# Cross-attention phase: the row-maximum transpose moves to an attention-value PSUM bank, and the normalise, project and residual steps are rescheduled on TensorE and VectorE

A Trainium2 kernel in raw Bass, reviewed for correctness before it was run.

## The reference

~~~python
import numpy as np
import jax
import jax.numpy as jnp
def _softmax(x, axis=-1):
    return jax.nn.softmax(x, axis=axis)
def _gelu(x):
    return jax.nn.gelu(x, approximate=True)
def _silu(x):
    return jax.nn.silu(x)
def _sigmoid(x):
    return jax.nn.sigmoid(x)
def _layernorm(x, axis=-1, eps=1e-05):
    m = jnp.mean(x, axis=axis, keepdims=True)
    v = jnp.var(x, axis=axis, keepdims=True)
    return (x - m) / jnp.sqrt(v + eps)
def _scatter_add(tgt, idx, src, axis=0):
    return tgt.at[idx].add(src)
def _segment_sum(src, seg, n):
    return jax.ops.segment_sum(src, seg, n)
kernel_name = 'mk_decoder_preln_d1_seqx_r8_fc4bb7'
def setup_inputs(seed: int=0):
    np.random.seed(seed)
    _w = jnp.asarray
    def _rec_inputs():
        import jax
        import jax.numpy as jnp
        _rk = jax.random.key(seed)
        x = 0.0002417 + 0.9998 * jax.random.normal(jax.random.fold_in(_rk, 1), (32, 128, 128), jnp.float32)
        _lenS = 128 - jax.random.randint(jax.random.fold_in(_rk, 7), (32,), 0, max(1, 128 // 4) + 1, jnp.int32)
        _lenS2 = 77 - jax.random.randint(jax.random.fold_in(_rk, 8), (32,), 0, max(1, 77 // 4) + 1, jnp.int32)
        _ctx_1024P = jax.random.normal(jax.random.fold_in(_rk, 11), (32, 16, 128), jnp.float32)
        _ctx_1024c = jax.random.dirichlet(jax.random.fold_in(_rk, 511), 0.3 * jnp.ones((16,), jnp.float32), (32, 77))
        _ctx_1024t = jnp.einsum('bsk,bkd->bsd', _ctx_1024c, _ctx_1024P)
        _ctx_1024t = _ctx_1024t * jax.lax.rsqrt(jnp.mean(jnp.square(_ctx_1024t)) + 1e-12) * 0.953939
        ctx_1024 = 7.22013e-05 + 1.00017 * (_ctx_1024t + 0.3 * jax.random.normal(jax.random.fold_in(_rk, 611), (32, 77, 128), jnp.float32))
        return (x, ctx_1024)
    x, ctx_1024 = _rec_inputs()
    def _L0_attn_setup():
        import jax, jax.numpy as jnp
        import numpy as np
        FEATS = 128
        HEAD = 16
        HEAD_DIM = FEATS // HEAD
        EPS = 1e-12
        def _l2norm(t):
            n = jnp.sqrt(jnp.sum(t * t, axis=-1, keepdims=True))
            return t / jnp.maximum(n, EPS)
        key = jax.random.key(seed)
        ks = jax.random.split(key, 10)
        s = 0.02
        inp = {'x': jax.random.normal(ks[0], (4, 256, FEATS), dtype=jnp.float32), 'Wq': jax.random.normal(ks[1], (FEATS, FEATS), dtype=jnp.float32) * s, 'bq': jnp.zeros((FEATS,), dtype=jnp.float32), 'Wk': jax.random.normal(ks[2], (FEATS, FEATS), dtype=jnp.float32) * s, 'bk': jnp.zeros((FEATS,), dtype=jnp.float32), 'Wv': jax.random.normal(ks[3], (FEATS, FEATS), dtype=jnp.float32) * s, 'bv': jnp.zeros((FEATS,), dtype=jnp.float32), 'Wo': jax.random.normal(ks[4], (FEATS, FEATS), dtype=jnp.float32) * s, 'bo': jnp.zeros((FEATS,), dtype=jnp.float32), 'm': jnp.full((HEAD,), 0.5, dtype=jnp.float32)}
        return inp
    _L0_attn_all = _L0_attn_setup()
    _L0_attn_in = {k: v for k, v in _L0_attn_all.items() if k in ('Wq', 'bq', 'Wk', 'bk', 'Wv', 'bv', 'Wo', 'bo', 'm')}
    del _L0_attn_all
    def _L0_xattn_setup():
        import jax, jax.numpy as jnp
        import numpy as np
        EMBED = 128
        HEADS = 16
        HEAD_DIM = EMBED // HEADS
        EXP_DIM = 2 * HEAD_DIM
        def _feature_map(x, fm_w, fm_b):
            z = jnp.einsum('nshd,ed->nshe', x, fm_w) + fm_b
            return jnp.concatenate([jnp.exp(z), jnp.exp(-z)], axis=-1)
        key = jax.random.key(seed)
        ks = jax.random.split(key, 7)
        N, S = (4, 256)
        values = jax.random.normal(ks[0], (N, S, EMBED), dtype=jnp.float32)
        keys_ = jax.random.normal(ks[1], (N, S, EMBED), dtype=jnp.float32)
        query = jax.random.normal(ks[2], (N, S, EMBED), dtype=jnp.float32)
        fm_w = jnp.eye(HEAD_DIM, dtype=jnp.float32) + 0.02 * jax.random.normal(ks[3], (HEAD_DIM, HEAD_DIM), dtype=jnp.float32)
        fm_b = 0.02 * jax.random.normal(ks[4], (HEAD_DIM,), dtype=jnp.float32)
        fc_w = jax.random.normal(ks[5], (EMBED, HEADS * EXP_DIM), dtype=jnp.float32) * (1.0 / np.sqrt(HEADS * EXP_DIM))
        fc_b = jnp.zeros((EMBED,), dtype=jnp.float32)
        return {'values': values, 'keys': keys_, 'query': query, 'fm_w': fm_w, 'fm_b': fm_b, 'fc_w': fc_w, 'fc_b': fc_b}
    _L0_xattn_all = _L0_xattn_setup()
    _L0_xattn_in = {k: v for k, v in _L0_xattn_all.items() if k in ('fm_w', 'fm_b', 'fc_w', 'fc_b')}
    del _L0_xattn_all
    def _L0_ffn_setup():
        import jax, jax.numpy as jnp
        import numpy as np
        B, S, H = (2, 256, 128)
        N, F, SF, K = (16, 128, 512, 1)
        key = jax.random.key(seed)
        ks = jax.random.split(key, 7)
        std = 0.02
        return {'hidden_states': jax.random.normal(ks[0], (B, S, H), dtype=jnp.float32), 'router_w': jax.random.normal(ks[1], (N, H), dtype=jnp.float32) * std, 'gate_up_proj': jax.random.normal(ks[2], (N, H, 2 * F), dtype=jnp.float32) * std, 'down_proj': jax.random.normal(ks[3], (N, F, H), dtype=jnp.float32) * std, 'shared_gate_w': jax.random.normal(ks[4], (SF, H), dtype=jnp.float32) * std, 'shared_up_w': jax.random.normal(ks[5], (SF, H), dtype=jnp.float32) * std, 'shared_down_w': jax.random.normal(ks[6], (H, SF), dtype=jnp.float32) * std}
    _L0_ffn_all = _L0_ffn_setup()
    _L0_ffn_in = {k: v for k, v in _L0_ffn_all.items() if k in ('router_w', 'gate_up_proj', 'down_proj', 'shared_gate_w', 'shared_up_w', 'shared_down_w')}
    del _L0_ffn_all
    return {'x': x, 'ctx_1024': ctx_1024, 'L0_attn_Wq': _L0_attn_in['Wq'], 'L0_attn_bq': _L0_attn_in['bq'], 'L0_attn_Wk': _L0_attn_in['Wk'], 'L0_attn_bk': _L0_attn_in['bk'], 'L0_attn_Wv': _L0_attn_in['Wv'], 'L0_attn_bv': _L0_attn_in['bv'], 'L0_attn_Wo': _L0_attn_in['Wo'], 'L0_attn_bo': _L0_attn_in['bo'], 'L0_attn_m': _L0_attn_in['m'], 'L0_xattn_fm_w': _L0_xattn_in['fm_w'], 'L0_xattn_fm_b': _L0_xattn_in['fm_b'], 'L0_xattn_fc_w': _L0_xattn_in['fc_w'], 'L0_xattn_fc_b': _L0_xattn_in['fc_b'], 'L0_ffn_router_w': _L0_ffn_in['router_w'], 'L0_ffn_gate_up_proj': _L0_ffn_in['gate_up_proj'], 'L0_ffn_down_proj': _L0_ffn_in['down_proj'], 'L0_ffn_shared_gate_w': _L0_ffn_in['shared_gate_w'], 'L0_ffn_shared_up_w': _L0_ffn_in['shared_up_w'], 'L0_ffn_shared_down_w': _L0_ffn_in['shared_down_w']}
def reference(x, ctx_1024, L0_attn_Wq, L0_attn_bq, L0_attn_Wk, L0_attn_bk, L0_attn_Wv, L0_attn_bv, L0_attn_Wo, L0_attn_bo, L0_attn_m, L0_xattn_fm_w, L0_xattn_fm_b, L0_xattn_fc_w, L0_xattn_fc_b, L0_ffn_router_w, L0_ffn_gate_up_proj, L0_ffn_down_proj, L0_ffn_shared_gate_w, L0_ffn_shared_up_w, L0_ffn_shared_down_w):
    import jax
    import jax.numpy as jnp
    def _L0_attn_ref(x, Wq, bq, Wk, bk, Wv, bv, Wo, bo, m):
        import jax, jax.numpy as jnp
        import numpy as np
        FEATS = 128
        HEAD = 16
        HEAD_DIM = FEATS // HEAD
        EPS = 1e-12
        def _l2norm(t):
            n = jnp.sqrt(jnp.sum(t * t, axis=-1, keepdims=True))
            return t / jnp.maximum(n, EPS)
        b, n, f = x.shape
        def proj(W, bias):
            y = x @ W + bias
            return y.reshape(b, n, HEAD, HEAD_DIM).transpose(0, 2, 1, 3)
        q = _l2norm(proj(Wq, bq))
        k = _l2norm(proj(Wk, bk))
        v = proj(Wv, bv)
        sim = jnp.einsum('bhid,bhjd->bhij', q, k)
        sigma_m = jax.nn.sigmoid(m).reshape(1, HEAD, 1, 1)
        scaling = jnp.asarray(n, dtype=x.dtype) ** sigma_m
        attn = sim / scaling
        out = jnp.einsum('bhij,bhjd->bhid', attn, v)
        out = out.transpose(0, 2, 1, 3).reshape(b, n, f)
        return out @ Wo + bo
    def _L0_xattn_ref(values, keys, query, fm_w, fm_b, fc_w, fc_b):
        import jax, jax.numpy as jnp
        import numpy as np
        EMBED = 128
        HEADS = 16
        HEAD_DIM = EMBED // HEADS
        EXP_DIM = 2 * HEAD_DIM
        def _feature_map(x, fm_w, fm_b):
            z = jnp.einsum('nshd,ed->nshe', x, fm_w) + fm_b
            return jnp.concatenate([jnp.exp(z), jnp.exp(-z)], axis=-1)
        N, S, _ = query.shape
        v = values.reshape(N, -1, HEADS, HEAD_DIM)
        k = keys.reshape(N, -1, HEADS, HEAD_DIM)
        q = query.reshape(N, -1, HEADS, HEAD_DIM)
        v, k, q = (_feature_map(x, fm_w, fm_b) for x in (v, k, q))
        scores = jnp.einsum('nqhd,nkhd->nhqk', q, k) / jnp.sqrt(jnp.float32(EMBED))
        attn = jax.nn.softmax(scores, axis=-1)
        out = jnp.einsum('nhql,nlhd->nqhd', attn, v)
        out = out.reshape(N, S, HEADS * EXP_DIM)
        return out @ fc_w.T + fc_b
    def _L0_ffn_ref(hidden_states, router_w, gate_up_proj, down_proj, shared_gate_w, shared_up_w, shared_down_w):
        import jax, jax.numpy as jnp
        import numpy as np
        B, S, H = (2, 256, 128)
        N, F, SF, K = (16, 128, 512, 1)
        b, s, h = hidden_states.shape
        hidden = hidden_states.reshape(-1, h)
        t = hidden.shape[0]
        logits = hidden @ router_w.T
        top_vals, top_idx = jax.lax.top_k(logits, K)
        scores = jnp.full_like(logits, -jnp.inf)
        scores = scores.at[jnp.arange(t)[:, None], top_idx].set(top_vals)
        scores = jax.nn.sigmoid(scores.astype(jnp.float32)).astype(hidden.dtype)
        routed_in = hidden[None, :, :] * scores.T[:, :, None]
        gate_up = jnp.einsum('nth,nhf->ntf', routed_in, gate_up_proj)
        gate, up = jnp.split(gate_up, 2, axis=-1)
        routed_out = jnp.einsum('ntf,nfh->nth', up * jax.nn.silu(gate), down_proj)
        expert_sum = routed_out.sum(axis=0)
        shared = jax.nn.silu(hidden @ shared_gate_w.T) * (hidden @ shared_up_w.T) @ shared_down_w.T
        return (shared + expert_sum).reshape(b, s, h)
    x = x + _L0_attn_ref(_layernorm(x, axis=-1), L0_attn_Wq, L0_attn_bq, L0_attn_Wk, L0_attn_bk, L0_attn_Wv, L0_attn_bv, L0_attn_Wo, L0_attn_bo, L0_attn_m)
    x = x + _L0_xattn_ref(ctx_1024, ctx_1024, _layernorm(x, axis=-1), L0_xattn_fm_w, L0_xattn_fm_b, L0_xattn_fc_w, L0_xattn_fc_b)
    x = x + _L0_ffn_ref(_layernorm(x, axis=-1), L0_ffn_router_w, L0_ffn_gate_up_proj, L0_ffn_down_proj, L0_ffn_shared_gate_w, L0_ffn_shared_up_w, L0_ffn_shared_down_w)
    return x
_drawn_inputs = setup_inputs
def setup_inputs(seed=0):
    import zlib
    import numpy as np
    out = dict(_drawn_inputs(seed))
    spreads = {'L0_attn_bq': (0.0, 0.742),
     'L0_attn_bk': (0.0, 0.4),
     'L0_attn_bv': (0.0, 0.411),
     'L0_attn_bo': (0.0, 0.1),
     'L0_attn_m': (0.5, 0.6),
     'L0_xattn_fc_b': (0.0, 0.8)}
    factors = {'L0_attn_Wk': 3.65,
     'L0_attn_Wv': 4.106,
     'L0_ffn_router_w': 8.0,
     'L0_ffn_gate_up_proj': 8.0,
     'L0_ffn_down_proj': 8.0,
     'L0_ffn_shared_gate_w': 8.0,
     'L0_ffn_shared_up_w': 8.0,
     'L0_ffn_shared_down_w': 8.0}
    for name, (base, spread) in spreads.items():
        noise = np.random.default_rng([zlib.crc32(name.encode()), seed]).standard_normal(out[name].shape)
        drawn = base * np.exp(spread * noise) if base else spread * noise
        out[name] = jnp.asarray(drawn.astype(out[name].dtype))
    for name, factor in factors.items():
        out[name] = (out[name] * factor).astype(out[name].dtype)
    return out
~~~

## The kernel before

This version passed the check below.

Parts that the change does not touch are left out, as marked.

~~~python
import math
from contextlib import ExitStack
import concourse.bass as bass
from concourse import mybir
ALU = mybir.AluOpType
ACT = mybir.ActivationFunctionType
AX = mybir.AxisListType
F32 = mybir.dt.float32
BF16 = mybir.dt.bfloat16
I32 = mybir.dt.int32
U32 = mybir.dt.uint32
P = 128
HEADS, HD = 16, 8
EX = 2 * HD
HALF = HEADS // 2
LN_EPS, L2_EPS = 1e-5, 1e-12
PARTS = 3
Q_PART = (0, 0, 0, 1, 1, 2)
K_PART = (0, 1, 2, 0, 1, 0)
Q_PART = (0, 0, 0, 1, 1, 2)
K_PART = (0, 1, 2, 0, 1, 0)
ROWS = len(Q_PART) * EX
SHIFT_ROWS = ROWS + PARTS
def decoder_layer(nc, t, out):
    B, S, D = t["x"].shape
    KEYS = t["ctx_1024"].shape[1]
    EXPERTS, _, FF3 = t["expert_w"].shape
    FF = FF3 // 3
    SF = t["shared_gateT"].shape[1]
    CH = SF // P
    TOK = B * S
    JP = 4
    NG = B // JP
    GT = JP * S
    JK = JP * KEYS
    JA = 2
    NA = B // JA
    NBUF = 4
    AHEAD = 4
    RING = 8
    TILES = TOK // P + EXPERTS
    SLOTS = TILES * P
    ROW = D + 4
    assert S == D == P and FF == P and HEADS * HD == D and GT == 512
    SCORE_SCALE = float(D) ** -0.5
    UNITS = ((0, 6), (6, 11), (11, 16))
    FIRST_PACK = (("ident", P), ("wqkv", 3 * D), ("bqkv", 3 * D), ("bo", D))
    SECOND_PACK = (("headmask", P), ("wo", D), ("fcb", D), ("signs", 2 * P), ("map_w", 2 * P), ("map_b", 1), ("signcol", 1),
                   ("before", P), ("expert_no", EXPERTS), ("tile_no", TILES), ("token_no", B))
    with ExitStack() as ctx:
        def sb(name, shape, dt=F32):
            return ctx.enter_context(nc.sbuf_tensor(name, shape, dt))
        def arena(name, size):
            start = nc.sbuf_base
            ctx.enter_context(nc.sbuf_tensor(name, [P, size // 4], F32))
# ... lines 56 to 67 left out
        def sem(name):
            return ctx.enter_context(nc.semaphore(name))
        bank = [ctx.enter_context(nc.psum_tensor(f"bank{i}", [P, 512], F32)) for i in range(8)]
        qparts = nc.dram_tensor("qparts", (NG, PARTS, EX, HEADS, GT), BF16).ap()
        kparts = nc.dram_tensor("kparts", (NG, PARTS, EX, HEADS, JK), BF16).ap()
        sorted_in = nc.dram_tensor("sorted_in", (SLOTS, ROW), F32).ap()
        routed = nc.dram_tensor("routed", (TOK + SLOTS, D), F32).ap()
# ... lines 75 to 111 left out
        for n in ("const_in", "weights_in", "filled", "scale_in", "map_ready", "esc", "esc_dve",
# ... lines 113 to 115 left out
                  "qres", "qmid", "qlo", "ctxTp", "ctxT", "zkp", "kf", "khi", "kres", "kmid", "klo", "vp", "v_ready",
                  "ap", "amax", "mhi", "mres", "mmid", "mlo", "mTp", "mT", "bp", "expd", "avp", "avs",
                  "ones_rows", "ones_in", "set", "tavp", "rden", "avn", "t2p", "t2", "fcp", "x2", "stat3", "mean3",
                  "xb2", "std3", "xn3", "h_kept", "hTp", "hT", "lgp", "lgT", "lgtp", "lg", "r_step", "oh", "rankp",
                  "escore", "sc_ready", "pos", "rows", "scat", "etile", "gup", "silu", "act", "downp", "x3", "tTp",
# ... lines 121 to 134 left out
        def is_first(g):
            return isinstance(g, int) and g == 0
        def wait_on_copy(v, semaphore, value):
            v.wait_ge(semaphore, value)
            v.tensor_copy(carrier[:], eps[:])
        LATE = [(fcw, "fc_wT"), (rw, "router_wT"), (sg, "shared_gateT"), (su, "shared_upT"), (sd, "shared_downT")]
# ... lines 141 to 194 left out
        def loop1(eng, step, after_first=None):
# ... lines 196 to 202 left out
            for i in range(-3, 0):
                at(0, i)
                if i == -3 and after_first is not None:
                    after_first(eng)
            with eng.Fori(0, NG // 2 - 2) as g2:
# ... lines 208 to 213 left out
        def dve_phase1(v):
            def statistics(g, k, stat, mean):
                for j in range(JP):
                    i = v.bn_stats(ln_stats[k][:, j], x_of(g, j))
# ... lines 218 to 228 left out
            def step(first, front, middle, back):
                if first:
                    g, par, g2 = first
                    v.wait_ge(x_in[par], g2 * 16 + 16)
                    statistics(g, 0, "stat1", "mean1")
                if middle:
                    g, par, _ = middle
# ... lines 236 to 244 left out
                if back:
# ... lines 246 to 250 left out
                    wait_on_copy(v, s["x1"], g + 1)
                    statistics(g, 1, "stat2", "mean2")
                    scale_and_bias(g, 1, "std2", "rstd2", "bias2")
                if front:
# ... lines 255 to 266 left out
        def act_phase1(a):
# ... lines 268 to 275 left out
            def step(first, front, middle, back):
# ... lines 277 to 280 left out
                if front:
                    g, par, _ = front
                    a.wait_ge(s["xT1p"], g + 1)
                    a.copy(xnT[par][:], bank[0][:]).then_inc(s["xT1"], 1)
                if first:
                    deviation(first[0], 0, "mean1", "std1")
# ... lines 287 to 296 left out
                if middle:
                    g = middle[0]
                    a.wait_ge(s["qTp"], g + 1)
                    a.copy(qT[:], bank[5][:]).then_inc(s["qT1"], 1)
                if back:
                    g = back[0]
                    a.wait_ge(s["xT2p"], g + 1)
                    a.copy(xT[:, bass.ds(g * GT, GT)], bank[7][:]).then_inc(s["xT2"], 1)
                if middle:
                    g = middle[0]
                    a.wait_ge(s["mwp"], g + 1)
                    a.copy(mw[:], bank[6][:]).then_inc(s["mw1"], 1)
            a.wait_ge(s["set"], 1)
            loop1(a, step)
# ... lines 311 to 445 left out
                if not first:
                    pe.wait_ge(s["v_ready"], g * 2)
                for hf in range(2):
                    for j in range(JP):
                        i = pe.transpose(bank[5 + j // 2][0:KEYS, (j % 2) * 2 * P + hf * P:(j % 2) * 2 * P + (hf + 1) * P],
                                         kf[par][hf][:, j * KEYS:(j + 1) * KEYS], ident[:])
                i.then_inc(s["vp"], 1)
            pe.wait_ge(s["xT2"], NG)
            loop2(pe, body)
        def act_phase2(a):
            def features(g, par, g2, hf, z, f, part, zp, f_done, hi_done, lo, sent):
                a.wait_ge(s[zp], g * 2 + (hf + 1))
                if not (isinstance(g, int) and g < 2):
                    a.wait_ge(s[lo], g * 2 + (hf - 3))
                i = a.activation(f, z, ACT.Exp, bias=map_b[:, hf:hf + 1])
                if f_done is not None:
                    i.then_inc(s[f_done], 1)
                if not (isinstance(g, int) and g < 2):
                    a.wait_ge(sent, g2 * 16)
                a.activation(part[:, 0], z, ACT.Exp, bias=map_b[:, hf:hf + 1]).then_inc(s[hi_done], 1)
            def body(g, par, g2):
                a.wait_ge(s["ctxTp"], g + 1)
                a.copy(ctxT[:], bank[0][:, 0:JK]).then_inc(s["ctxT"], 1)
                for hf in range(2):
                    features(g, par, g2, hf, bank[1 + hf][:, 0:JK], kf[par][hf], kpart[par][hf],
                             "zkp", "kf", "khi", "klo", k_sent[par][hf])
                for hf in range(2):
                    features(g, par, g2, hf, bank[3 + hf][:], qf[par][hf], qpart[par][hf],
                             "zqp", None, "qhi", "qlo", q_sent[par][hf])
                a.wait_ge(s["vp"], g + 1)
                for jj in range(2):
                    a.copy(vals[:, bass.ds(g * JP + 2 * jj, 2), :, 0:EX],
                           bank[5 + jj][0:KEYS].rearrange("p (j e h) -> p j h e", j=2, e=EX)).then_inc(s["v_ready"], 1)
            a.wait_ge(s["map_ready"], 2)
            loop2(a, body)
        def dve_phase2(v):
            def body(g, par, g2):
                if not is_first(g):
                    v.wait_ge(s["qlo"], g * 2)
                for hf in range(2):
                    v.wait_ge(s["qhi"], g * 2 + (hf + 1))
                    v.tensor_tensor(res_q[hf][:], qf[par][hf], qpart[par][hf][:, 0], ALU.subtract).then_inc(s["qres"], 1)
                for hf in range(2):
                    v.wait_ge(s["qres"], g * 2 + (hf + 1))
                    v.tensor_copy(qpart[par][hf][:, 1], res_q[hf][:]).then_inc(s["qmid"], 1)
                for hf in range(2):
                    v.wait_ge(s["qmid"], g * 2 + (hf + 1))
                    v.tensor_tensor(qpart[par][hf][:, 2], res_q[hf][:], qpart[par][hf][:, 1], ALU.subtract).then_inc(s["qlo"], 1)
            loop2(v, body)
        def pool_phase2(p):
            def body(g, par, g2):
                if not is_first(g):
                    p.wait_ge(s["klo"], g * 2)
                for hf in range(2):
                    p.wait_ge(s["khi"], g * 2 + (hf + 1))
                    p.tensor_tensor(res_k[hf][:], kf[par][hf], kpart[par][hf][:, 0], ALU.subtract).then_inc(s["kres"], 1)
                for hf in range(2):
                    p.wait_ge(s["kres"], g * 2 + (hf + 1))
                    p.tensor_tensor(kpart[par][hf][:, 1], res_k[hf][:], eps_p[:].broadcast_to([P, JK]), ALU.add).then_inc(s["kmid"], 1)
                for hf in range(2):
                    p.wait_ge(s["kmid"], g * 2 + (hf + 1))
                    p.tensor_tensor(kpart[par][hf][:, 2], res_k[hf][:], kpart[par][hf][:, 1], ALU.subtract).then_inc(s["klo"], 1)
            loop2(p, body)
        late = arena("late", 72704)
        sb3 = late()
        stage = [sb3, sb3, early()]
        qst = [place(f"qst{i}", [SHIFT_ROWS, HEADS, GT], BF16) for i, place in enumerate(stage)]
        kst = [place(f"kst{i}", [SHIFT_ROWS, HEADS, JK], BF16) for i, place in enumerate(stage)]
        qst.append(nc.alloc_sbuf_tensor_at("qst3", [SHIFT_ROWS, HEADS, GT], BF16, offset=xT_at))
        kst.append(nc.alloc_sbuf_tensor_at("kst3", [SHIFT_ROWS, HEADS, JK], BF16, offset=qkv_at))
        PROBS = 6
        mx = sb3("mx", [P, JA, HEADS])
        mres = sb3("mres_s", [P, JA, HEADS])
        mpart = sb3("mpart", [P, JA, PARTS + 1, HEADS], BF16)
        mT = [sb3(f"mT{i}", [P, S], BF16) for i in range(2)]
        prob = [sb3(f"prob{i}", [KEYS, 4, S]) for i in range(PROBS)]
        avs = sb3("avs_s", [P, 512])
        rden = sb3("rden_s", [P, HEADS])
        avn = sb3("avn_s", [P, HEADS, EX])
        avnT = sb3("avnT", [P, 2 * P])
        LOADS = 16 * (len(Q_PART) + len(K_PART))
        HALF_LOADS = LOADS // 2
        def home(g, j):
            return g // 2 % NBUF, (g % 2) * JA + j
        def loads(g):
            return (g // 2 - 1) * HALF_LOADS
        def shifts(g):
            return (g // 2 + 1) * (16 * JA)
        def load(eng, group, i):
            r = group % NBUF
            landed = early_in[group] if group < 2 else parts_in[i % 2]
            eng.dma_start(qst[r][i:ROWS:len(Q_PART)], qparts[group, Q_PART[i]]).then_inc(landed, 16)
            eng.dma_start(kst[r][i:ROWS:len(K_PART)], kparts[group, K_PART[i]]).then_inc(landed, 16)
        def ones(sp, k):
            sp.dma_start(kst[k][ROWS:SHIFT_ROWS].rearrange("r h k -> r (h k)").bitcast(I32), t["ones"]).then_inc(s["ones_in"], 16)
        def sp_phase3(sp):
            for g in range(NA):
                if g == 1:
                    all_sent(sp, NG // 2)
                    sp.wait_ge(s["vp"], NG)
                    sp.wait_ge(s["ones_in"], 32)
                    for k in range(2, NBUF):
                        ones(sp, k)
                sp.wait_ge(s["mT"], g + 1)
                for j in range(JA):
                    at = j * (PARTS + 1) * HEADS
                    r, c = home(g, j)
                    sp.dma_start(qst[r][ROWS:SHIFT_ROWS, :, c * S:(c + 1) * S], mT[g % 2][at:at + PARTS * HEADS]).then_inc(m_in[g % 2], 16)
        AV_BANK = (4, 5)
        FC, MT = slice(2 * P, 3 * P), slice(3 * P, 3 * P + S // 2)
        STEPS = 4 * B
        def pe_phase3(pe):
            def scores(b, u):
                r, c = home(b // JA, b % JA)
                h0, h1 = UNITS[u]
                n = b * len(UNITS) + u
                if u == 0 and b % JP == 0 and b < 2 * JP:
                    pe.wait_ge(early_in[b // JP], LOADS)
                if u == 0 and b % JP == 0 and b >= 2 * JP:
                    for k in range(2):
                        pe.wait_ge(parts_in[k], loads(b // JA))
                if n >= 2:
                    pe.wait_ge(s["amax"], n - 1)
                for h in range(h0, h1):
                    i = pe.matmul(bank[n % 2][:, (h - h0) * KEYS:(h - h0 + 1) * KEYS],
                                  qst[r][0:ROWS, h, c * S:(c + 1) * S], kst[r][0:ROWS, h, c * KEYS:(c + 1) * KEYS],
                                  start=True, stop=True)
                i.then_inc(s["ap"], 1)
            def turn_shift(g):
                pe.wait_ge(s["mlo"], g + 1)
                if g > 0:
                    pe.wait_ge(s["mT"], g)
                b = g * JA + JA - AHEAD
                if b >= 3:
                    pe.wait_ge(s["x2"], b - 2)
                pe.transpose(bank[7][:, MT].bitcast(BF16), mpart[:].rearrange("p j a h -> p (j a h)"),
                             ident_b[:]).then_inc(s["mTp"], 1)
            def shifted(n):
                b, u = n // 4, n % 4
                g = b // JA
                r, t = home(g, b % JA)
                if u == 0 and b % JA == 0:
                    if g == 4:
                        pe.wait_ge(s["ones_in"], 64)
                    pe.wait_ge(m_in[g % 2], shifts(g))
                if n >= 2:
                    pe.wait_ge(s["expd"], n - 1)
                for c in range(4):
                    h = 4 * u + c
                    i = pe.matmul(bank[2 + n % 2][0:KEYS, c * S:(c + 1) * S],
                                  kst[r][0:SHIFT_ROWS, h, t * KEYS:(t + 1) * KEYS],
                                  qst[r][0:SHIFT_ROWS, h, t * S:(t + 1) * S], start=True, stop=True)
                i.then_inc(s["bp"], 1)
            def attend(n):
                b, u = n // 4, n % 4
                pe.wait_ge(s["expd"], n + 1)
                if u == 0 and b >= 2:
                    pe.wait_ge(s["avs"], b - 1)
                for c in range(4):
                    i = pe.matmul(bank[AV_BANK[b % 2]][32 * c:32 * c + EX + 1, u * P:(u + 1) * P],
                                  vals[:, b, 4 * u + c], prob[n % PROBS][:, c], start=True, stop=True)
                i.then_inc(s["avp"], 1)
            def turn_values(b):
                pe.wait_ge(s["avs"], b + 1)
                if b > 0:
                    pe.wait_ge(s["avn"], b)
                for u in range(4):
                    i = pe.transpose(bank[6][:, u * P:(u + 1) * P], avs[:, u * P:(u + 1) * P], ident[:])
                i.then_inc(s["tavp"], 1)
            def turn_back(b):
                pe.wait_ge(s["avn"], b + 1)
                if b > 0:
                    pe.wait_ge(s["x2"], b)
                pe.wait_ge(s["mT"], min((b + 2 + AHEAD) // JA, NA))
                for k in range(2):
                    i = pe.transpose(bank[7][:, k * P:(k + 1) * P], avn[:, k * HALF:(k + 1) * HALF].rearrange("p h e -> p (h e)"), ident[:])
                i.then_inc(s["t2p"], 1)
            def project(b):
                pe.wait_ge(s["t2"], b + 1)
                for k in range(2):
                    i = pe.matmul(bank[7][:, FC], avnT[:, k * P:(k + 1) * P], fcw[:, k], start=(k == 0), stop=(k == 1))
                i.then_inc(s["fcp"], 1)
            pe.wait_ge(s["ones_in"], 32)
            pe.wait_ge(s["weights_in"], 16 * len(LATE))
            pe.wait_ge(s["v_ready"], 2 * NG)
            for b in range(AHEAD):
                for u in range(len(UNITS)):
                    scores(b, u)
                if b >= JA and b % JA == 0:
                    turn_shift(b // JA - 1)
            for _ in range(5):
                pe.matmul(bank[AV_BANK[0]][:, 0:2 * P], ident[:], fcw[:].rearrange("p k f -> p (k f)"), start=True, stop=True)
            for n in range(STEPS):
                b, u = n // 4, n % 4
                shifted(n)
                if u == 1 and b >= 1:
                    for k in range(4):
                        attend(4 * (b - 1) + k)
                if u != 1 and b + AHEAD < B:
                    scores(b + AHEAD, (0, None, 1, 2)[u])
                if u == 0 and b % JA == 0 and (b + AHEAD) // JA - 1 < NA:
                    turn_shift((b + AHEAD) // JA - 1)
                if u == 2 and b >= 2:
                    turn_back(b - 2)
                if u == 3 and b >= 1:
                    turn_values(b - 1)
                if u == 3 and b >= 2:
                    project(b - 2)
            for k in range(4):
                attend(4 * (B - 1) + k)
            turn_back(B - 2)
            project(B - 2)
            turn_values(B - 1)
            turn_back(B - 1)
            project(B - 1)
        def dve_phase3(v):
            def maxima(b, u):
                h0, h1 = UNITS[u]
                n = b * len(UNITS) + u
                v.wait_ge(s["ap"], n + 1)
                v.tensor_reduce(mx[:, b % JA, h0:h1], bank[n % 2][:, 0:(h1 - h0) * KEYS].rearrange("p (h k) -> p h k", k=KEYS),
                                AX.X, ALU.max, negate=True).then_inc(s["amax"], 1)
            def parts(g):
                v.wait_ge(s["amax"], (g + 1) * (3 * JA))
                if g > 0:
                    v.wait_ge(s["mTp"], g)
                v.tensor_copy(mpart[:, :, 0], mx[:]).then_inc(s["mhi"], 1)
                v.wait_ge(s["mhi"], g + 1)
                v.tensor_tensor(mres[:], mx[:], mpart[:, :, 0], ALU.subtract).then_inc(s["mres"], 1)
                v.wait_ge(s["mres"], g + 1)
                v.tensor_copy(mpart[:, :, 1], mres[:]).then_inc(s["mmid"], 1)
                v.wait_ge(s["mmid"], g + 1)
                v.tensor_tensor(mpart[:, :, 2], mres[:], mpart[:, :, 1], ALU.subtract).then_inc(s["mlo"], 1)
            def divide(b):
                v.wait_ge(s["tavp"], b + 1)
                if b > 0:
                    v.wait_ge(s["x2"], b)
                av = bank[6][:].rearrange("p (h w) -> p h w", w=32)
                v.reciprocal(rden[:], av[:, :, EX:EX + 1].rearrange("p h o -> p (h o)")).then_inc(s["rden"], 1)
                v.wait_ge(s["rden"], b + 1)
                if b > 0:
                    v.wait_ge(s["t2p"], b)
                v.tensor_tensor(avn[:], av[:, :, 0:EX], rden[:].rearrange("p (h o) -> p h o", o=1).broadcast_to([P, HEADS, EX]),
                                ALU.mult).then_inc(s["avn"], 1)
            def add_attention(b):
                v.wait_ge(s["xb2"], b + 1)
                v.wait_ge(s["fcp"], b + 1)
                v.tensor_tensor(xs[:, b], bank[7][:, FC], xs[:, b], ALU.add).then_inc(s["x2"], 1)
            def statistics(b):
                v.bn_stats(stats3[:, b], xs[:, b]).then_inc(s["stat3"], 1)
            v.wait_ge(s["ones_rows"], 1)
            for b in range(AHEAD):
                for u in range(len(UNITS)):
                    maxima(b, u)
                if b % JA == JA - 1:
                    parts(b // JA)
            for b in range(B):
                for u in range(len(UNITS)):
                    if b + AHEAD < B:
                        maxima(b + AHEAD, u)
                if b % JA == JA - 1 and b + AHEAD < B:
                    parts((b + AHEAD) // JA)
                if b >= 2:
                    add_attention(b - 2)
                if b >= 1:
                    divide(b - 1)
                if b >= 2:
                    statistics(b - 2)
            add_attention(B - 2)
            divide(B - 1)
            statistics(B - 2)
            add_attention(B - 1)
            wait_on_copy(v, s["x2"], B)
            statistics(B - 1)
        def act_phase3(a):
            def copy_shift(g):
                a.wait_ge(s["mTp"], g + 1)
                if g >= 2:
                    a.wait_ge(m_in[g % 2], shifts(g - 2))
                a.copy(mT[g % 2][:], bank[7][:, MT].bitcast(BF16)).then_inc(s["mT"], 1)
            def exponentials(n):
                a.wait_ge(s["bp"], n + 1)
                if n >= PROBS:
                    a.wait_ge(s["avp"], n - PROBS + 1)
                a.activation(prob[n % PROBS][:].rearrange("p c t -> p (c t)"), bank[2 + n % 2][0:KEYS], ACT.Exp,
                             scale=SCORE_SCALE).then_inc(s["expd"], 1)
            def copy_values(b):
                a.wait_ge(s["avp"], 4 * b + 4)
                if b > 0:
                    a.wait_ge(s["tavp"], b)
                a.copy(avs[:], bank[AV_BANK[b % 2]][:]).then_inc(s["avs"], 1)
            def copy_back(b):
                a.wait_ge(s["t2p"], b + 1)
                if b > 0:
                    a.wait_ge(s["fcp"], b)
                a.copy(avnT[:], bank[7][:, 0:2 * P]).then_inc(s["t2"], 1)
            for g in range(AHEAD // JA - 1):
                copy_shift(g)
            for n in range(STEPS):
                b, u = n // 4, n % 4
                exponentials(n)
                if u == 0 and b % JA == 0 and (b + AHEAD) // JA - 1 < NA:
                    copy_shift((b + AHEAD) // JA - 1)
                if u == 1 and b >= 1:
                    copy_values(b - 1)
                if u == 2 and b >= 2:
                    copy_back(b - 2)
            copy_values(B - 1)
            copy_back(B - 2)
            copy_back(B - 1)
        def pool_phase3(p):
            def add_bias(b):
                p.tensor_tensor(xs[:, b], xs[:, b], fcb[:], ALU.add).then_inc(s["xb2"], 1)
            p.wait_ge(s["xn2"], NG)
            for b in range(JA):
                add_bias(b)
            all_sent(p, NG // 2)
            p.wait_ge(s["vp"], NG)
            for group in range(2, NG):
                if group >= NBUF:
                    p.wait_ge(s["bp"], (group - NBUF + 1) * (4 * JP))
                for i in range(len(Q_PART)):
                    if group > 2 or i >= 2:
                        p.wait_ge(parts_in[i % 2], (group - 2) * HALF_LOADS + 32 * (i // 2))
                    load(p, group, i)
                    if i < JP:
                        add_bias((group - 2) * JP + JA + i)
            for b in range((NG - 2) * JP + JA, B):
                add_bias(b)
        sb4 = late()
        N_LG = B * EXPERTS
        h_rows = sb4("h_rows", [P, B, ROW])
        lgT = [sb4(f"lgT{i}", [EXPERTS, GT]) for i in range(2)]
        lg = sb4("lg_s", [P, N_LG])
        best = sb4("best", [P, B])
        wrk = sb4("wrk", [P, N_LG])
        low = sb4("low", [P, B])
        oh = sb4("oh_s", [P, N_LG])
        oh_b = sb4("oh_b", [P, N_LG], BF16)
        tot = sb4("tot", [P, N_LG])
        cum = sb4("cum", [P, N_LG])
        onesf = sb4("onesf", [P, N_LG])
        cnt = sb4("cnt", [P, EXPERTS])
        cnt_i = sb4("cnt_i", [P, EXPERTS], I32)
        tiles_f = sb4("tiles_f", [P, EXPERTS])
        tile_end = sb4("tile_end", [P, EXPERTS])
        adj = sb4("adj", [P, EXPERTS])
        esc = sb4("esc_s", [P, B])
        score = sb4("score_s", [P, B])
        posf = sb4("posf", [P, B])
        pos = sb4("pos_s", [P, B], I32)
        owner_w = sb4("owner_w", [P, TILES, EXPERTS])
        owner_f = sb4("owner_f", [P, TILES])
        owner = sb4("owner", [P, TILES], I32)
        s_g = [sb4(f"s_g{i}", [P, GT]) for i in range(2)]
        act = [sb4(f"act{i}", [P, GT]) for i in range(CH)]
        sb5 = early()
        t_row = [sb5(f"t_row{i}", [P, ROW]) for i in range(RING)]
        t_w = [sb5(f"t_w{i}", [P, FF3]) for i in range(RING)]
        t_hT = [sb5(f"t_hT{i}", [P, P]) for i in range(2)]
        t_sg = [sb5(f"t_sg{i}", [P, P]) for i in range(2)]
        t_act = [sb5(f"t_act{i}", [P, P]) for i in range(2)]
        t_no = [sb5(f"t_no{i}", [P, 1], I32) for i in range(RING)]
        t_y = [sb5(f"t_y{i}", [P, D]) for i in range(RING)]
        y_back = [sb4(f"y_back{i}", [P, 2 * JP, D]) for i in range(NG // 2)]
        def bc(ap, n):
            return ap.rearrange("p (m o) -> p m o", o=1).broadcast_to([P, ap.shape[1], n])
        def rep(ap, n):
            return ap.rearrange("p (o m) -> p o m", o=1).broadcast_to([P, n, ap.shape[1]])
        def dve_phase4(v):
            def step(i):
                steps[0] += 1
                i.then_inc(s["r_step"], 1)
                v.wait_ge(s["r_step"], steps[0])
            steps = [0]
            def gated(g, c):
                v.wait_ge(s["silu"], g * CH + (c + 1))
                v.tensor_tensor(act[c][:], bank[BK_UP[c % 2]][:], s_g[c % 2][:], ALU.mult).then_inc(s["act"], 1)
            def add_down(g, par):
                v.wait_ge(s["downp"], g + 1)
                x_g = seqs(xs, g).rearrange("p j f -> p (j f)")
                v.tensor_tensor(x_g, bank[BK_DOWN[par]][:], x_g, ALU.add).then_inc(s["x3"], 1)
            v.wait_ge(s["stat3"], B)
            for b in range(B):
                i = v.bn_aggr(mv[:, b], stats3[:, b])
            i.then_inc(s["mean3"], 1)
            v.wait_ge(s["std3"], 1)
            step(v.reciprocal(rstd[:], std[:]))
            for g in range(NG):
                if g >= 2:
# ... lines 836 to 850 left out
            step(v.scalar_tensor_tensor(out=wrk3, in0=wrk3, scalar=-float(EXPERTS), in1=rep(expert_no[:], B),
                                        op0=ALU.mult, op1=ALU.add))
            step(v.tensor_reduce(low[:], wrk3, AX.X, ALU.min))
            step(v.tensor_tensor(oh3, wrk3, bc(low[:], EXPERTS), ALU.is_equal))
            v.tensor_copy(oh_b[:], oh[:]).then_inc(s["oh"], 1)
# ... lines 856 to 886 left out
            step(v.tensor_reduce(owner_f[:], owner_w[:], AX.X, ALU.add))
            step(v.tensor_scalar(owner_f[:], owner_f[:], float(EXPERTS - 1), None, ALU.min))
            v.tensor_copy(owner[:], owner_f[:]).then_inc(s["etile"], 1)
            for c in range(1, CH):
# ... lines 891 to 916 left out
            def body(n, r, k):
# ... lines 918 to 920 left out
                if mixed(n, 2) is not None:
                    mixed_gated(mixed(n, 2))
                if mixed(n, 5) is not None and mixed(n, 5) % CH == CH - 1:
                    mixed_add(ALONE + mixed(n, 5) // CH)
            mul(0, 0)
# ... lines 926 to 932 left out
        BK_GATE, BK_UP, BK_DOWN = (0, 1), (2, 7), (3, 4)
        BK_LOGITS, BK_LG = (2, 5), 6
        BK_RANK, BK_COUNT = 5, 6
        SCALED = -(-B // (2 * CH - 1))
        ALONE = NG - 2
        PACE = TILES // ((NG - ALONE) * CH)
        MIX_GATE, MIX_UP, MIX_DOWN = 6, 7, 5
        TILE_TURN, TILE_DOWN = 0, (1, 4)
# ... lines 941 to 953 left out
        def act_phase4(a):
            a.wait_ge(s["mean3"], 1)
            a.activation(std[:], mv[:, :, 1], ACT.Sqrt, bias=eps[:]).then_inc(s["std3"], 1)
            for i in range(NG + 1):
                if i < NG:
                    a.wait_ge(s["hTp"], i + 1)
                    a.copy(xT[:, i * GT:(i + 1) * GT], bank[i % 2][:]).then_inc(s["hT"], 1)
                if i >= 1:
                    a.wait_ge(s["lgp"], i)
                    if i >= 3:
                        a.wait_ge(s["lgtp"], i - 2)
                    a.copy(lgT[(i - 1) % 2][:], bank[BK_LOGITS[i % 2]][0:EXPERTS]).then_inc(s["lgT"], 1)
            a.wait_ge(s["lg"], 1)
            a.activation(score[:], esc[:], ACT.Exp, scale=-1.0).then_inc(s["escore"], 1)
            def shared(g, par):
                for c in range(CH):
                    a.wait_ge(s["gup"], g * CH + (c + 1))
                    if not (is_first(g) and c < 2):
                        a.wait_ge(s["act"], g * CH + (c - 1))
                    a.activation(s_g[c % 2][:], bank[BK_GATE[c % 2]][:], ACT.Silu).then_inc(s["silu"], 1)
                    if isinstance(g, int):
                        n = g * CH + c
                        if n == 1:
                            a.wait_ge(s["sc_ready"], 1)
                            a.wait_ge(s["h_kept"], NG)
                        for b in range(max(n - 1, 0) * SCALED, min(n * SCALED, B)):
                            a.activation(h_rows[:, b, 0:D], h_rows[:, b, 0:D], ACT.Copy, scale=posf[:, b:b + 1]).then_inc(s["rows"], 1)
            loop_shared(a, shared)
            def turned(n, r):
                a.wait_ge(s["tTp"], n + 1)
                a.copy(t_hT[r % 2][:], bank[TILE_TURN][:, 0:P]).then_inc(s["tT"], 1)
            def gated(n, r):
                a.wait_ge(s["tgup"], n + 1)
# ... lines 987 to 991 left out
            def body(n, r, k):
# ... lines 993 to 996 left out
                if mixed(n, 2) is not None:
                    mixed_silu(mixed(n, 2))
                if n >= 2 and not last_tile(n, RING - 2):
                    load_rows(n + (RING - 2), (r + RING - 2) % RING)
            def load_rows(n, r):
# ... lines 1002 to 1011 left out
        def pool_phase4(p):
            p.wait_ge(s["x2"], B)
            p.memset(h_rows[:, :, D:ROW], 0.0).then_inc(s["rows"], 1)
            p.wait_ge(s["rows"], 1)
# ... lines 1016 to 1030 left out
        def pe_phase4(pe):
# ... lines 1032 to 1048 left out
            def down(g, par, c):
                pe.wait_ge(s["act"], g * CH + (c + 1))
                for j in range(JP):
                    i = pe.matmul(bank[BK_DOWN[par]][:, j * D:(j + 1) * D], act[c][:, j * P:(j + 1) * P], sd[:, c],
                                  start=(c == 0 and j == 0), stop=(c == CH - 1), skip_group_check=True)
                if c == CH - 1:
                    i.then_inc(s["downp"], 1)
            def shared(g, par):
                first = is_first(g)
                for c in range(CH):
                    if not (first and c < 2):
                        pe.wait_ge(s["act"], g * CH + (c - 1))
                    pe.matmul(bank[BK_GATE[c % 2]][:], sg[:, c * P:(c + 1) * P], xT[:, bass.ds(g * GT, GT)], start=True, stop=True)
# ... lines 1062 to 1065 left out
                    elif not first:
                        down(g - 1, 1 - par, CH - 1)
                    if first and c == 1:
                        pe.wait_ge(s["oh"], 1)
                        pe.matmul(bank[BK_RANK][:], before[:], oh_b[:], start=True, stop=True)
# ... lines 1071 to 1081 left out
            def mixed_down(m):
# ... lines 1083 to 1086 left out
                for j in range(JP):
                    i = pe.matmul(bank[MIX_DOWN][:, j * D:(j + 1) * D], act[c][:, j * P:(j + 1) * P], sd[:, c],
                                  start=(c == 0 and j == 0), stop=(c == CH - 1), skip_group_check=True)
                if c == CH - 1:
                    i.then_inc(s["downp"], 1)
# ... lines 1092 to 1154 left out
        def pool_fill(p):
            p.memset(eps_p[:], 0.0)
            p.memset(mpart[:], 0.0).then_inc(s["ones_rows"], 1)
        block = ctx.enter_context(nc.Block())
        @block.sync
# ... lines 1160 to 1193 left out
def kernel(**inputs):
# ... lines 1195 to 1198 left out
    B, S, D = x.shape
# ... lines 1200 to 1215 left out
    def number_rows(row):
        return np.tile(np.asarray(row, dtype=f32), (P, 1))
# ... lines 1218 to 1220 left out
    fm_w = np.tile(np.repeat(np.asarray(inputs["L0_xattn_fm_w"]).T, HEADS, axis=1), (HEADS, 2))
# ... lines 1222 to 1234 left out
    for name, a in arrays.items():
        a = np.ascontiguousarray(a)
        feed[f"in_{name}"] = a
        t[name] = nc.dram_tensor(f"in_{name}", a.shape, mybir.dt.from_np(a.dtype), kind="ExternalInput").ap()
    out = nc.dram_tensor("out_x", (B, S, D), F32, kind="ExternalOutput").ap()
# ... lines 1240 to 1243 left out
~~~

## The change

The transposed row maxima used to share bank 7 with the turn-back and output projection, so each `turn_shift` from `turn_shift(3)` on had to wait for a residual add and each `turn_back` for a ScalarE copy. The change puts this transpose in `MT_BANK = AV_BANK[0]`, in the window after one even batch's values have been copied out and before the next even batch writes there. `turn_values` and `project` move to the start of a later batch on TensorE. VectorE runs `divide`, `add_attention` and `statistics` after the first maxima of a batch, so the long dependency chain has more slack.

~~~diff
--- before.py
+++ after.py
@@ -552,8 +552,9 @@
                     r, c = home(g, j)
                     sp.dma_start(qst[r][ROWS:SHIFT_ROWS, :, c * S:(c + 1) * S], mT[g % 2][at:at + PARTS * HEADS]).then_inc(m_in[g % 2], 16)
         AV_BANK = (4, 5)
         FC, MT = slice(2 * P, 3 * P), slice(3 * P, 3 * P + S // 2)
+        MT_BANK = AV_BANK[0]
         STEPS = 4 * B
         def pe_phase3(pe):
             def scores(b, u):
                 r, c = home(b // JA, b % JA)
@@ -574,12 +575,9 @@
             def turn_shift(g):
                 pe.wait_ge(s["mlo"], g + 1)
                 if g > 0:
                     pe.wait_ge(s["mT"], g)
-                b = g * JA + JA - AHEAD
-                if b >= 3:
-                    pe.wait_ge(s["x2"], b - 2)
-                pe.transpose(bank[7][:, MT].bitcast(BF16), mpart[:].rearrange("p j a h -> p (j a h)"),
+                pe.transpose(bank[MT_BANK][:, MT].bitcast(BF16), mpart[:].rearrange("p j a h -> p (j a h)"),
                              ident_b[:]).then_inc(s["mTp"], 1)
             def shifted(n):
                 b, u = n // 4, n % 4
                 g = b // JA
@@ -600,8 +598,10 @@
                 b, u = n // 4, n % 4
                 pe.wait_ge(s["expd"], n + 1)
                 if u == 0 and b >= 2:
                     pe.wait_ge(s["avs"], b - 1)
+                if u == 0 and b % JA == 0:
+                    pe.wait_ge(s["mT"], min((b + AHEAD) // JA, NA))
                 for c in range(4):
                     i = pe.matmul(bank[AV_BANK[b % 2]][32 * c:32 * c + EX + 1, u * P:(u + 1) * P],
                                   vals[:, b, 4 * u + c], prob[n % PROBS][:, c], start=True, stop=True)
                 i.then_inc(s["avp"], 1)
@@ -615,9 +615,8 @@
             def turn_back(b):
                 pe.wait_ge(s["avn"], b + 1)
                 if b > 0:
                     pe.wait_ge(s["x2"], b)
-                pe.wait_ge(s["mT"], min((b + 2 + AHEAD) // JA, NA))
                 for k in range(2):
                     i = pe.transpose(bank[7][:, k * P:(k + 1) * P], avn[:, k * HALF:(k + 1) * HALF].rearrange("p h e -> p (h e)"), ident[:])
                 i.then_inc(s["t2p"], 1)
             def project(b):
@@ -642,16 +641,18 @@
                     for k in range(4):
                         attend(4 * (b - 1) + k)
                 if u != 1 and b + AHEAD < B:
                     scores(b + AHEAD, (0, None, 1, 2)[u])
+                if u == 0 and b >= 2:
+                    turn_values(b - 2)
+                if u == 0 and b >= 3:
+                    project(b - 3)
                 if u == 0 and b % JA == 0 and (b + AHEAD) // JA - 1 < NA:
                     turn_shift((b + AHEAD) // JA - 1)
                 if u == 2 and b >= 2:
                     turn_back(b - 2)
-                if u == 3 and b >= 1:
-                    turn_values(b - 1)
-                if u == 3 and b >= 2:
-                    project(b - 2)
+            turn_values(B - 2)
+            project(B - 3)
             for k in range(4):
                 attend(4 * (B - 1) + k)
             turn_back(B - 2)
             project(B - 2)
@@ -702,16 +703,18 @@
             for b in range(B):
                 for u in range(len(UNITS)):
                     if b + AHEAD < B:
                         maxima(b + AHEAD, u)
+                    if u == 0 and b >= 2:
+                        divide(b - 2)
+                    if u == 0 and b >= 3:
+                        add_attention(b - 3)
+                        statistics(b - 3)
                 if b % JA == JA - 1 and b + AHEAD < B:
                     parts((b + AHEAD) // JA)
-                if b >= 2:
-                    add_attention(b - 2)
-                if b >= 1:
-                    divide(b - 1)
-                if b >= 2:
-                    statistics(b - 2)
+            divide(B - 2)
+            add_attention(B - 3)
+            statistics(B - 3)
             add_attention(B - 2)
             divide(B - 1)
             statistics(B - 2)
             add_attention(B - 1)
@@ -721,9 +724,9 @@
             def copy_shift(g):
                 a.wait_ge(s["mTp"], g + 1)
                 if g >= 2:
                     a.wait_ge(m_in[g % 2], shifts(g - 2))
-                a.copy(mT[g % 2][:], bank[7][:, MT].bitcast(BF16)).then_inc(s["mT"], 1)
+                a.copy(mT[g % 2][:], bank[MT_BANK][:, MT].bitcast(BF16)).then_inc(s["mT"], 1)
             def exponentials(n):
                 a.wait_ge(s["bp"], n + 1)
                 if n >= PROBS:
                     a.wait_ge(s["avp"], n - PROBS + 1)
~~~

## The check

The check is the build for the chip, then a run in the instruction-level simulator with its race detector on. The run must end, and the outputs must be finite and agree with the reference within bounds. The ways it can end:

A. it passes
B. a data race: two accesses to the same memory (SBUF, PSUM or DRAM) that nothing orders, a PSUM bank conflict among them
C. a semaphore race: a wait that different increments can meet, or an increment or clear that is not ordered with a wait and can change what the wait sees
D. deadlock or hang: instructions wait on each other for ever, whether the build finds the cycle, the simulator stops, or the run times out
E. NaN or inf turns up in an output or on the way
F. wrong values: finite, but they differ from the reference by more than the check allows
G. a read of memory that was never written or still holds another tile's data, or an access out of bounds
H. the build refuses the kernel: no space, an operand or instruction that the hardware rules do not allow, or a check of the builder such as low-precision accumulation
I. the chip stops the program with an error

## The review, before the run

Sizes: B=32, JA=2, AHEAD=4, NA=16, STEPS=128.

**VectorE order against its own semaphore (least trust).** `divide` is not touched and still has `if b > 0: v.wait_ge(s["x2"], b)`. `x2` is incremented only by `add_attention`, on the same VectorE queue, once per batch.
- The old loop ran `add_attention(b - 2)` and then `divide(b - 1)`. That `divide` waits for x2 >= b-1, which had already been issued.
- The new loop runs `divide(b - 2)` and then `add_attention(b - 3)`. `divide(b - 2)` waits for x2 >= b-2, which includes the increment of `add_attention(b - 3)`, the next item in the queue.

Trip by trip:
- At b=2, `divide(0)` has no such wait, and `turn_values(0)` supplies tavp=1. This trip passes.
- At b=3, VectorE finishes `maxima(7, 0)` and enters `divide(1)`. tavp reaches 2 from `turn_values(1)`. It then waits for x2 >= 1 while x2 is 0, because `add_attention(0)` stands behind it.
- No other engine increments x2, so VectorE stops for good.
- TensorE goes on through `attend` of batch 2 and `scores(7, 1)`, whose amax >= 21 is already met. It then blocks in `turn_back(1)` on avn >= 2.
- ScalarE blocks in `copy_back(1)` on t2p >= 2.

The tail repeats the inversion with `divide(B - 2)` before `add_attention(B - 3)`. The wait probably served to let the previous read of `rden` finish. The preceding avn count would give that without the cycle.

**Bank 4, warm-up against `copy_shift(0)`.** In the prelude, `turn_shift(0)` (b=2) now writes bank 4 columns 384:448, and ScalarE's `copy_shift(0)` reads them. TensorE then runs three `scores` and five warm-up matmuls into `bank[AV_BANK[0]][:, 0:2 * P]`.
- TensorE waits only on amax in between, and that VectorE chain never waits on ScalarE. Nothing orders the copy before the warm-up.
- The columns are disjoint but the bank and quadrants are the same. The Trainium skill's PSUM page forbids two engines there at once.
- About three maxima of roughly 0.6 µs separate `turn_shift(0)` from the warm-up, against a copy of a few hundred nanoseconds, so real overlap is unlikely.
- A detector that demands ordering per bank would report this before the hang. This is the main rival outcome.

**Bank 4 in steady state.** At even b, `turn_values(b - 2)` waits avs >= b-1, so batch b-2 has been copied out before `turn_shift(b/2+1)` writes. `attend` of even b waits mT >= min(b/2+2, 16), which covers every transpose issued by then. For b=0 it needs 2 copies, for b=28 it needs 16. Safe.

**Stale contents of bank 4.** `copy_values` reads all 128 partitions, including the gaps 32c+17..32c+31. These may now hold pairs of bf16 maxima read as fp32. Finite bf16 values give finite words, and `av[:, :, 0:EX]` and column EX skip the gaps. Safe.

**Bank 7.** It now holds only the turn-back and FC results. `turn_back(b)` waits x2 >= b, `project(b)` waits t2 >= b+1, and `add_attention(b)` waits fcp. Dropping the mT and x2 guards here is correct.

**Bank 6 and `avs`.** `turn_values(b)` waits avs >= b+1 and avn >= b. `copy_values(b)` waits tavp >= b. Each is supplied earlier in the TensorE order. Safe.

**Other counts.**
- `exponentials(n)` needs avp >= n-5, and `attend` at u=1 supplies it.
- `parts(2)` follows `maxima(5, 2)`, in time for `turn_shift(2)`.
- `copy_back(b-2)` needs fcp >= b-2, supplied by `project(b-3)` at u=0.

**Shapes, dtypes and numerics.** The transpose keeps the same bitcast slice and only the bank index changes. The arithmetic is unchanged.

Chances: A 2%, B 24%, C 1%, D 70%, E 1%, F 1%, G 0.5%, H 0.5%, I 0%.

Forecast: D.

## The result

The version failed with a data race.

~~~text
PsumBankConflict: PSUM bank conflict (core 0): PE WRITE(bank4) and the earlier Activation READ(bank4) both use PSUM bank 4, partitions 0-31, and nothing orders them: the earlier instruction is Activation instruction #219 and engine PE is only synchronized with Activation instructions through #218. Two engines may not access one 2048-byte PSUM bank within the same 32-partition quadrant at the same time, reads included and whether or not their bytes overlap (here partitions 0-127 on Activation and 0-127 on PE): the bank is one single-ported RAM per partition and the hardware does not arbitrate. On trn2 the NEFF runs to completion and NRT reports TRAINIUM_NC_ERROR_TYPE_PSUM_COLLISION (NRT_EXEC_COMPLETED_WITH_ERR, code 1004), a colliding read can return corrupted data and a colliding Activation or DVE write is mostly dropped; measured for every pairing of a PE write, an Activation read or write and a DVE read or write in one block, clean across quadrants and across banks. Order the two with a semaphore wait, or put them on different banks. (neuron-cc's scheduler fences such pairs, in a pass concourse does not run; Tile serializes the accesses to each PSUM bank.)
Prior Instruction I-7689 : ACT TensorCopy wait:S[mTp]>=1 out=[dt.bfloat16@mT0_98_set:[[128, 128], [1, 128]]] in=[dt.bfloat16@bank4_set+768:[[1024, 128], [1, 128]]]  update:S[mT]++1
Current Instruction I-2276 :  PE Matmult out=[dt.float32@bank4_set:[[512, 128], [1, 256]]] in=[dt.float32@fcw_set:[[256, 128], [1, 256]], dt.float32@first_pack_set:[[1024, 128], [1, 128]]] start_tensor_calc=True stop_tensor_calc=True tile_size=(128, 128) tile_position=(0, 0) 
~~~

## The repair

A later version passed the same check. Against the failing version:

~~~diff
--- before.py
+++ after.py
@@ -627,37 +627,37 @@
             pe.wait_ge(s["ones_in"], 32)
             pe.wait_ge(s["weights_in"], 16 * len(LATE))
             pe.wait_ge(s["v_ready"], 2 * NG)
             for b in range(AHEAD):
                 for u in range(len(UNITS)):
                     scores(b, u)
                 if b >= JA and b % JA == 0:
                     turn_shift(b // JA - 1)
             for _ in range(5):
-                pe.matmul(bank[AV_BANK[0]][:, 0:2 * P], ident[:], fcw[:].rearrange("p k f -> p (k f)"), start=True, stop=True)
+                pe.matmul(bank[AV_BANK[1]][:, 0:2 * P], ident[:], fcw[:].rearrange("p k f -> p (k f)"), start=True, stop=True)
             for n in range(STEPS):
                 b, u = n // 4, n % 4
                 shifted(n)
                 if u == 1 and b >= 1:
                     for k in range(4):
                         attend(4 * (b - 1) + k)
                 if u != 1 and b + AHEAD < B:
                     scores(b + AHEAD, (0, None, 1, 2)[u])
+                if u == 0 and b >= 3:
+                    project(b - 3)
                 if u == 0 and b >= 2:
                     turn_values(b - 2)
-                if u == 0 and b >= 3:
-                    project(b - 3)
                 if u == 0 and b % JA == 0 and (b + AHEAD) // JA - 1 < NA:
                     turn_shift((b + AHEAD) // JA - 1)
                 if u == 2 and b >= 2:
                     turn_back(b - 2)
+            project(B - 3)
             turn_values(B - 2)
-            project(B - 3)
             for k in range(4):
                 attend(4 * (B - 1) + k)
             turn_back(B - 2)
             project(B - 2)
             turn_values(B - 1)
             turn_back(B - 1)
             project(B - 1)
         def dve_phase3(v):
             def maxima(b, u):
@@ -698,27 +698,28 @@
             for b in range(AHEAD):
                 for u in range(len(UNITS)):
                     maxima(b, u)
                 if b % JA == JA - 1:
                     parts(b // JA)
             for b in range(B):
                 for u in range(len(UNITS)):
                     if b + AHEAD < B:
                         maxima(b + AHEAD, u)
+                    if u == 0 and b >= 3:
+                        add_attention(b - 3)
                     if u == 0 and b >= 2:
                         divide(b - 2)
                     if u == 0 and b >= 3:
-                        add_attention(b - 3)
                         statistics(b - 3)
                 if b % JA == JA - 1 and b + AHEAD < B:
                     parts((b + AHEAD) // JA)
+            add_attention(B - 3)
             divide(B - 2)
-            add_attention(B - 3)
             statistics(B - 3)
             add_attention(B - 2)
             divide(B - 1)
             statistics(B - 2)
             add_attention(B - 1)
             wait_on_copy(v, s["x2"], B)
             statistics(B - 1)
         def act_phase3(a):
             def copy_shift(g):
~~~

## Which parts matter

Each of these was run through the same check:

- the repair without its part at lines 645 to 648 (from `if u == 0 and b >= 2:`) of the failing version: passed the check
- the repair without its part at lines 653 to 654 (from `turn_values(B - 2)`) of the failing version: passed the check
- only the part of the repair at lines 636 to 636 (from `pe.matmul(bank[AV_BANK[0]][:, 0:2 * P], ident[:], fcw[:].rearrange("p `) of the failing version: deadlocked ("DeadlockException: Deadlock detected! / simulate(): machine quiescent with 6 timeline(s) still parked — deadlock: /   core 0 I-1360: parked on SemWait { wait: SyncWait { sync_type: semaphore, id: 165, ant_name: Some("bp"), wait_mode: sem_ge_imm, wait_value: Some(16), wait_reg: None }, receive_overhead_ns: 8 }")
- the repair without its part at lines 707 to 707 (from `if u == 0 and b >= 2:`) of the failing version: deadlocked ("DeadlockException: Deadlock detected! / simulate(): machine quiescent with 6 timeline(s) still parked — deadlock: /   core 0 I-1360: parked on SemWait { wait: SyncWait { sync_type: semaphore, id: 165, ant_name: Some("bp"), wait_mode: sem_ge_imm, wait_value: Some(16), wait_reg: None }, receive_overhead_ns: 8 }")
- the repair without its part at lines 710 to 710 (from `add_attention(b - 3)`) of the failing version: failed with a data race ("RaceCondition: Single-core race (core 0) / READ(xs) without proper synchronization with prior op WRITE(xs) which is DVE instruction #354, but this READ is only synchronized with DVE instructions through #352. / Prior Instruction I-6099 : DVE TensorTensor wait:S[fcp]>=1 out=[dt.float32@xs_set:[[4096, 128], [1, 128]]] in=[dt.float32@bank7_set+256:[[512, 128], [1, 128]], dt.float32@xs_set:[[4096, 128], [1, 128]]] op=AluOpType.add  update:S[x2]++1")
- the repair without its part at lines 714 to 715 (from `divide(B - 2)`) of the failing version: deadlocked ("DeadlockException: Deadlock detected! / simulate(): machine quiescent with 16 timeline(s) still parked — deadlock: /   core 0 I-1458: parked on SemWait { wait: SyncWait { sync_type: semaphore, id: 178, ant_name: Some("x2"), wait_mode: sem_ge_imm, wait_value: Some(32), wait_reg: None }, receive_overhead_ns: 35 }")

## Why

**The reported conflict.** The change sets `MT_BANK = AV_BANK[0]`, which is bank 4. The unchanged warm-up line still writes the same bank: `pe.matmul(bank[AV_BANK[0]][:, 0:2 * P], ident[:], ...)`. Before the change the transposed maxima were in bank 7, so the two never met.

Order of events in the prelude:
1. At b=2 TensorE issues `turn_shift(0)` into bank 4, columns 384:448, and increments mTp.
2. ScalarE starts its phase with `copy_shift(0)`, which waits mTp>=1 and reads those columns. This is the tool's prior instruction: offset 768 in bf16 elements is column 384 in fp32.
3. TensorE issues the three `scores` of batch 3 and then the five warm-up matmuls. The tool's current instruction is one of these, with `fcw` and the identity pack as inputs.

After `turn_shift(0)`, TensorE waits only on amax before the warm-up. VectorE increments amax, and its `maxima` wait only on ap from TensorE. `parts(1)` waits for mTp, also from TensorE. No chain passes through `copy_shift(0)`.

TensorE's last wait on ScalarE before the warm-up is `pe.wait_ge(s["v_ready"], 2 * NG)`. That fits "only synchronized with Activation instructions through #218", with the copy as #219. The columns are disjoint, but bank and quadrants are the same.

**What cures it.** The warm-up moves to `AV_BANK[1]`. With only that line the run gets past the conflict and deadlocks, so the line removes this fault and uncovers another. It is a cure: bank 5's phase-2 contents have been read by then, as v_ready shows, and its next user is TensorE's own `attend`. A wait for mT>=1 before the warm-up should also order the pair (not run).

**The deadlock behind it.** At b=3 VectorE has `divide(1)` ahead of `add_attention(0)`. `divide(1)` waits x2>=1, and only `add_attention` increments x2. TensorE then issues `shifted(14)`, which makes bp 15, and stops in `turn_back(1)` on avn>=2. The printed waiter on bp>=16 fits Pool's wait for group 4, which is `(4 - 4 + 1) * 16`.

The repair puts `add_attention(b - 3)` before `divide(b - 2)` (lines 707 and 710) and makes the same swap in the tail (714 to 715). With the old tail the run deadlocks. The loop supplies x2=29, and `divide(30)` wants 30 ahead of `add_attention(29)`.

**A third fault in the same lines.** The failing version places `statistics(b - 3)` directly after `add_attention(b - 3)` with no wait between. The run that keeps line 710 makes the add twice, the second time with that adjacency, and the detector reports a READ(xs) behind an add. Counting back from #354, the add, gives #353 the multiply and #352 the reciprocal that the rden wait covers. In the repaired order, `divide`'s x2 wait stands between add and statistics and orders them.

**Not needed.** The TensorE swaps of `project` and `turn_values` (645 to 648 and 653 to 654) can each be left out, and the check still passes. Leaving out both together was not run.

**Not settled.** No run has the whole repair without line 636. The run without line 707 has no `add_attention` in the loop at all, so it does not test the order by itself.

## On a chip

The Trainium skill's PSUM page says that a TensorE write overlapping a ScalarE read in one bank and quadrant raises PSUM_COLLISION (status 1004), even on disjoint columns, and that colliding readers mostly get wrong data, with a smaller share of it wrong for smaller footprints. Harm therefore needs real overlap in time, and nothing shown tells whether the copy would still be running at the warm-up. By the code, the x2 cycle would hang this version on a chip in any case.

## The review in hindsight

The review named the failing pair exactly: the warm-up against `copy_shift(0)` in bank 4, with "Nothing orders the copy before the warm-up." It still chose D. The step that went wrong is letting "so real overlap is unlikely", an estimate of durations, lower the odds of a report. The check counts accesses that "nothing orders", so durations do not matter. The warm-up also stands before the step loop, ahead of the b=3 trip where the hang begins. The review even wrote that such a detector "would report this before the hang", and then gave it 24%.

The deadlock analysis was right, down to the b=3 trip and the tail. The partial runs bear it out, but as the second failure.

One real miss: "The wait probably served to let the previous read of `rden` finish." In the old order `add_attention(b - 2)`, `divide(b - 1)`, `statistics(b - 2)`, that x2 wait also ordered the add before the statistics. The new lines put `add_attention(b - 3)` and `statistics(b - 3)` next to each other, which shows the lost order without a run. The review's idea of replacing the wait with one on avn would have left that race in place.

## What to carry to other kernels

When a buffer moves to another PSUM bank, list every user of the new bank, including warm-up or dummy matmuls, and find a semaphore path for each pair of accesses by different engines that share a 32-partition quadrant; disjoint columns and long gaps do not count as order. When steps on one in-order queue are swapped, check each wait for an increment that now stands behind it, and check which later reads that wait was ordering. With several faults present, a run may report just the one it meets first, so a hang in a loop can hide behind a conflict in the prelude.
